# A change to a kernel

A Trainium2 kernel in Tile for eight cores. Each change is traced through the code before it is run; then its result is given, and at the end why.

## The inputs

From the reference program:

~~~python
kernel_name = 'mk_macaron_d1_jaxref_r4_8f3172'
~~~

The reference program's inputs, by name, type and shape, before any split over the cores:

~~~text
L0_attn_x: bfloat16 [2, 1024, 512]
L0_attn_w_qkv: bfloat16 [1536, 512]
L0_attn_w_out: bfloat16 [512, 512]
L0_attn_b_out: bfloat16 [512]
L0_ffn_gate_up_proj: bfloat16 [8, 704, 512]
L0_ffn_down_proj: bfloat16 [8, 512, 352]
L0_ffn_router_w: bfloat16 [8, 512]
~~~

## The kernel

This version passes the check below.

~~~python
from concourse import mybir, bass
from concourse.masks import make_identity, make_upper_triangular
from concourse.libnrt import PhysicalAddress, get_dma_mask_from_physical, logical_to_physical_core_id
from concourse.kernels.custom_comms.operand import DstId, remote_transfer
G8 = [list(range(8))]
BF = mybir.dt.bfloat16
F32 = mybir.dt.float32
I32 = mybir.dt.int32
ACT = mybir.ActivationFunctionType
ALU = mybir.AluOpType
AX = mybir.AxisListType
E, H, D = 8, 352, 512
W = 118
HS = (0, 118, 234)
C = 64
LIMIT = C
SCALE = float(32 ** -0.5)
SAFE = 40.0
UNSAFE_ABOVE = (SAFE / SCALE) ** 2
SHARD = ("core_a", "core_b", "hbm")
def input_shard_spec():
    return {
        "L0_attn_x": ("core_a", ("core_b", "hbm"), None),
        "L0_ffn_gate_up_proj": (SHARD, None, None),
        "L0_ffn_down_proj": (SHARD, None, None),
    }
def engine_split(arm, ranks, per):
    odd = arm.node_id_4 & 1
    base = arm.logical - arm.logical % 8
    ps = logical_to_physical_core_id(arm.logical, odd, trn_type="TRN2")
    taken, res = 0, []
    for r in ranks:
        pd = logical_to_physical_core_id(base + r, odd, trn_type="TRN2")
        free = get_dma_mask_from_physical(ps, pd) & ~taken
        mine = [e for e in range(16) if free >> e & 1][:per]
        assert len(mine) == per, (ps, pd, len(mine))
        m = sum(1 << e for e in mine)
        taken |= m
        res.append((r, PhysicalAddress.from_phys(pd), m))
    return res
def group4_send(tc, cc, sem, src_of, dst_of):
    for arm in tc.SwitchCoreId([mybir.EngineType.Pool]):
        me = arm.logical % 8
        grp = [me // 4 * 4 + i for i in range(4)]
        cc.remote_dma_fused([
            remote_transfer(
                dst_ids=[DstId(rid=pa.rid, pnc=pa.pnc)], dma_engine_mask=m,
                remote_sem=sem.sem, src=src_of(r % 4), dst=dst_of(me % 4))
            for r, pa, m in engine_split(arm, grp, 4)])
def kernel(tc, ins, outs):
    nc = tc.nc
    x_in = ins["L0_attn_x"]
    wqkv, wout, bout = ins["L0_attn_w_qkv"], ins["L0_attn_w_out"], ins["L0_attn_b_out"]
    gup, dpj, rw = ins["L0_ffn_gate_up_proj"], ins["L0_ffn_down_proj"], ins["L0_ffn_router_w"]
    out = outs[0]
    pid = nc.sync.partition_id()
    hg = pid % 4
    with tc.sbuf_pool(name="const", bufs=1) as cp, tc.sbuf_pool(name="work", bufs=2) as wp:
        guT = [cp.tile([128, 8, 4 * 2 * W], BF, name=f"guT{p}") for p in range(3)]
        dpT = [cp.tile([128, 8, 3 * 256], BF, name=f"dpT{i}") for i in range(2)]
        hA = [cp.tile([128, 4, 4, 128], BF, name=f"hA{t}") for t in range(2)]
        oA = [cp.tile([128, 4, 128], BF, name=f"oA{t}") for t in range(2)]
        gath = [cp.tile([128, 8, n], BF, name=f"gath{i}") for i, n in enumerate((512, 256, 256))]
        shared = [t[:] for t in guT + dpT + hA + oA + gath]
        coll_cm = tc.collective(replica_groups=G8, shared_outs=shared, sems=13)
        cc = coll_cm.__enter__()
        S_W, S_H, S_O, S_F, S_P = cc.sems[0:5], cc.sems[5:7], cc.sems[7:9], cc.sems[9:12], cc.sems[12]
        ld_cm = tc.sbuf_pool(name="ld", bufs=1)
        ld = ld_cm.__enter__()
        x0 = cp.tile([128, 2, 512], BF, name="x0")
        gp = [ld.tile([W, 2, 512], BF, name=f"gp{p}") for p in range(3)]
        dp0 = ld.tile([128, 4, 352], BF, name="dp0")
        rw0 = cp.tile([8, 512], BF, name="rw0")
        wq0 = ld.tile([128, 3, 512], BF, name="wq0")
        wo0 = ld.tile([128, 4, 512], BF, name="wo0")
        bo0 = cp.tile([1, 512], BF, name="bo0")
        xv = x_in[0].rearrange("(t p) d -> p t d", p=128)
        gv = gup[0].rearrange("(s h) d -> h s d", s=2)
        nc.sync.dma_start(out=x0[:, 0, :], in_=xv[:, 0, :])
        nc.scalar.dma_start(out=x0[:, 1, :], in_=xv[:, 1, :])
        nc.sync.dma_start(out=gp[0][:], in_=gv[HS[0]:HS[0] + W])
        nc.scalar.dma_start(out=rw0[:], in_=rw[:, :])
        for p in (1, 2):
            nc.sync.dma_start(out=gp[p][:], in_=gv[HS[p]:HS[p] + W])
        nc.sync.dma_start(out=dp0[:], in_=dpj[0].rearrange("(c p) h -> p c h", p=128))
        def late_loads():
            nc.gpsimd.tensor_copy(wq0[0:1, 0, 0:1], gu_mine[1][0:1, 0, 0, 0:1])
            nc.gpsimd.tensor_copy(wo0[0:1, 0, 0:1], gu_mine[1][0:1, 0, 0, 0:1])
            wq_v = wqkv[:, :].rearrange("(s r) d -> r s d", s=3)
            nc.sync.dma_start(out=wq0[:], in_=wq_v[bass.ds(hg * 128, 128)])
            nc.sync.dma_start(out=wo0[:], in_=wout[:, :].rearrange("(c p) d -> p c d", p=128))
            nc.sync.dma_start(out=bo0[:], in_=bout[:].rearrange("(a d) -> a d", a=1))
        ident = cp.tile([128, 128], BF, name="ident")
        make_identity(nc, ident[:])
        triu = cp.tile([128, 128], BF, name="triu")
        make_upper_triangular(nc, triu[:], val=1.0, diag=True)
        iota = cp.tile([128, C], BF, name="iota")
        nc.gpsimd.iota(iota[:], pattern=[[1, C]], base=1, channel_multiplier=0, allow_small_or_imprecise_dtypes=True)
        ones_row = cp.tile([1, 128], BF, name="ones_row")
        nc.vector.memset(ones_row[:], 1.0)
        ones_sq = cp.tile([128, 128], BF, name="ones_sq")
        nc.vector.memset(ones_sq[:], 1.0)
        mhalf = cp.tile([128, 1], F32, name="mhalf")
        nc.vector.memset(mhalf[:], -0.5)
        heads = cp.tile([128, 4], BF, name="heads")
        nc.vector.memset(heads[:], 0.0)
        for h in range(4):
            nc.vector.memset(heads[h * 32:(h + 1) * 32, h:h + 1], 1.0)
        gu_mine = [ld.tile([128, 4, 2, W], BF, name=f"gu_mine{p}") for p in range(3)]
        dp_mine = [ld.tile([128, 3, 256], BF, name=f"dp_mine{i}") for i in range(2)]
        for i in range(2):
            nc.vector.memset(dp_mine[i][:], 0.0)
        wqT = cp.tile([128, 4, 384], BF, name="wqT")
        woT = cp.tile([128, 4, 512], BF, name="woT")
        rwT = cp.tile([128, 4, 8], BF, name="rwT")
        res = [cp.tile([128, 512], F32, name=f"res{t}") for t in range(2)]
        acc = [cp.tile([128, 512], F32, name=f"acc{t}") for t in range(2)]
        fin = [cp.tile([128, 512], BF, name=f"fin{t}") for t in range(2)]
        hT = cp.tile([128, 4, 256], BF, name="hT")
        hs = [cp.tile([128, 512], BF, name=f"h{t}") for t in range(2)]
        cw = [cp.tile([128, 8], F32, name=f"cw{t}") for t in range(2)]
        sel = [cp.tile([128, 8], BF, name=f"sel{t}") for t in range(2)]
        oh = [cp.tile([128, 8, C], BF, name=f"oh{t}") for t in range(2)]
        wo = [cp.tile([128, 8, C], BF, name=f"wo{t}") for t in range(2)]
        ohT = cp.tile([128, 8, 128], BF, name="ohT")
        keep = cp.tile([128, 1], F32, name="keep")
        def norm(src, h):
            st = wp.tile([128, 6], F32, name="bnst")
            nc.vector.bn_stats(out=st[:], in_=src)
            mv = wp.tile([128, 2], F32, name="mv")
            nc.vector.bn_aggr(out=mv[:], in_=st[:])
            ve = wp.tile([128, 1], F32, name="ve")
            nc.vector.tensor_scalar(ve[:], mv[:, 1:2], 1e-5, None, ALU.add)
            rs = wp.tile([128, 1], F32, name="rs")
            nc.gpsimd.tensor_tensor(rs[:], ve[:], mhalf[:], ALU.pow)
            nc.vector.tensor_scalar(h, src, mv[:, 0:1], rs[:], ALU.subtract, ALU.mult)
        def transpose4(dst, h, ps, tag):
            tp = ps.tile([128, 4, 128], BF, tag=tag, name="tph")
            for c in range(4):
                nc.tensor.transpose(tp[:, c, :], h[:, c * 128:(c + 1) * 128], ident[:])
            nc.vector.tensor_copy(dst, tp[:])
        def route(t, src, ps, tag):
            norm(src, hs[t][:])
            transpose4(hT[:, :, t * 128:(t + 1) * 128], hs[t], ps, tag)
            weights = choose(t, ps, tag)
            sp = ps.tile([128, 8], F32, tag=tag, name="sp")
            nc.tensor.matmul(sp[:], triu[:], sel[t][:], start=True, stop=True)
            sl = wp.tile([128, 8], BF, name="sl")
            nc.vector.tensor_tensor(sl[:], sp[:], sel[t][:], ALU.mult)
            nc.vector.tensor_tensor(oh[t][:], iota[:].unsqueeze(1).to_broadcast([128, 8, C]), sl[:].unsqueeze(2).to_broadcast([128, 8, C]), ALU.is_equal)
            weights()
            cwb = wp.tile([128, 8], BF, name="cwb")
            nc.vector.tensor_copy(cwb[:], cw[t][:])
            nc.gpsimd.tensor_tensor(wo[t][:], oh[t][:], cwb[:].unsqueeze(2).to_broadcast([128, 8, C]), ALU.mult)
        def choose(t, ps, tag):
            lp = ps.tile([128, 8], F32, tag=tag, name="lp")
            for c in range(4):
                nc.tensor.matmul(lp[:], hT[:, c, t * 128:(t + 1) * 128], rwT[:, c, :], start=c == 0, stop=c == 3)
            m8 = wp.tile([128, 8], F32, name="m8")
            nc.vector.max(m8[:], lp[:])
            nm = wp.tile([128, 1], F32, name="nm")
            nc.gpsimd.tensor_scalar(nm[:], m8[:, 0:1], -1.0, None, ALU.mult)
            mr = wp.tile([128, 8], F32, name="mr")
            nc.gpsimd.memset(mr[:], 3.0e38)
            nc.vector.tensor_copy(mr[:, 0:2], m8[:, 0:2])
            rp = wp.tile([128, 8], F32, name="rp")
            nc.vector.match_replace(rp[:], mr[:], lp[:], -3.0e38)
            nc.vector.tensor_tensor(sel[t][:], rp[:], lp[:], ALU.not_equal)
            ex = wp.tile([128, 8], F32, name="ex")
            nc.scalar.activation(ex[:], lp[:], ACT.Exp, bias=nm[:])
            def weights():
                sm = wp.tile([128, 1], F32, name="sm")
                nc.vector.scalar_tensor_tensor(ex[:], ex[:], 1.0, sel[t][:], ALU.mult, ALU.mult, accum_out=sm[:])
                rc = wp.tile([128, 1], F32, name="rc")
                nc.vector.reciprocal(rc[:], sm[:])
                nc.vector.tensor_scalar(cw[t][:], ex[:], rc[:], 0.25, ALU.mult, ALU.mult)
            return weights
        def experts(psf, wf, wfb, base, on_sums):
            hg = [wfb.tile([128, 2, 8, C], BF, name=f"hg{c}") for c in range(4)]
            aT = [wfb.tile([128, 3, 2, 128], BF, name=f"aT{i}") for i in range(4)]
            ysb = [[wfb.tile([128, 2, 256], BF, name=f"ysb{i}{j}") for j in range(4)] for i in range(2)]
            np_ = psf.tile([128, 2, 8], F32, tag="y", name="np")
            for t in range(2):
                nc.tensor.matmul(np_[:, t, :], ones_sq[:], sel[t][:], start=True, stop=True)
            for t in range(2):
                for c in range(4):
                    g = psf.tile([128, 8, C], F32, tag="gu", name="g", bufs=4)
                    nc.tensor.matmul(g[:].rearrange("p a b -> p (a b)"), hs[t][:, c * 128:(c + 1) * 128], oh[t][:].rearrange("p a b -> p (a b)"), start=True, stop=True)
                    if c % 2:
                        nc.vector.tensor_copy(hg[c][:, t], g[:])
                    else:
                        nc.scalar.copy(hg[c][:, t], g[:])
            mxc = wf.tile([128, 1], F32, name="mxc")
            nc.vector.tensor_reduce(mxc[:], np_[:].rearrange("p a b -> p (a b)"), AX.X, ALU.max)
            cnt = wf.tile([1, 1], I32, name="cnt")
            nc.vector.tensor_copy(cnt[:], mxc[0:1, :])
            nc.vector.tensor_scalar(keep[:], mxc[:], LIMIT + 0.5, None, ALU.is_le)
            n = nc.values_load(cnt[:], min_val=0, max_val=128)
            with tc.If(n > LIMIT):
                dense_loop(base, wf, psf)
            def down(i, ep):
                y = psf.tile([128, 2, 256], F32, tag="y", name="y")
                for e2 in range(2):
                    e = ep * 2 + e2
                    wd = dpT[i][:, e, :].rearrange("q (p d) -> q p d", p=3)
                    for p in range(3):
                        nc.tensor.matmul(y[:, e2, :], aT[ep][:W, p, e2, :], wd[:W, p, :], start=p == 0, stop=p == 2)
                nc.scalar.copy(ysb[i][ep][:], y[:])
            accp = [psf.tile([128, 2, 256], F32, name=f"accp{t}", bufs=1) for t in range(2)]
            def scatter(i):
                for e in range(E):
                    for t in range(2):
                        r = slice(64 * t, 64 * t + 64)
                        nc.tensor.matmul(accp[t][:, i, :], ohT[r, e, :], ysb[i][e // 2][r, e % 2, :], start=e == 0, stop=e == 7)
            for p in range(3):
                for ep in range(4):
                    hidden(p, ep, lambda c, e: hg[c][:, :, e, :], aT[ep], psf, wf)
                if p == 0:
                    tp = psf.tile([128, 8, 128], BF, tag="y", name="tpo")
                    for t in range(2):
                        for e in range(E):
                            nc.tensor.transpose(tp[64 * t:64 * t + 64, e, :], wo[t][:, e, :], ident[:])
                    nc.scalar.copy(ohT[:], tp[:])
            for i in range(2):
                for ep in range(4):
                    down(i, ep)
            for i in range(2):
                scatter(i)
            on_sums([a[:].rearrange("p a b -> p (a b)") for a in accp])
        def hidden(p, ep, moving, a, psf, wf):
            gu = psf.tile([128, 2, 2, 128], F32, tag="gu", name="gu", bufs=4)
            for e2 in range(2):
                e = ep * 2 + e2
                wg = guT[p][:, e, :].rearrange("q (c s w) -> q c s w", c=4, s=2)
                for s in range(2):
                    for c in range(4):
                        nc.tensor.matmul(gu[:W, s, e2, :], wg[:, c, s, :], moving(c, e), start=c == 0, stop=c == 3)
            th = wf.tile([128, 2, 128], F32, name="th")
            nc.scalar.activation(th[:W], gu[:W, 0], ACT.Tanh, scale=0.5)
            sg = wf.tile([128, 2, 128], F32, name="sg")
            nc.vector.scalar_tensor_tensor(sg[:W], th[:W], 1.0, gu[:W, 0], ALU.add, ALU.mult)
            nc.vector.tensor_tensor(a[:W, p], sg[:W], gu[:W, 1], ALU.mult)
        def dense(t, psf, wf, wfb, on_half):
            aT = [wfb.tile([128, 3, 2, 128], BF, name=f"aD{t}{i}") for i in range(4)]
            for ep in range(4):
                for p in range(3):
                    hidden(p, ep, lambda c, e: hT[:, c, t * 128:(t + 1) * 128], aT[ep], psf, wf)
            for i in range(2):
                cols = slice(i * 256, i * 256 + 256)
                for ep in range(4):
                    y = psf.tile([128, 2, 256], F32, tag="y", name="y")
                    for e2 in range(2):
                        e = ep * 2 + e2
                        wd = dpT[i][:, e, :].rearrange("q (p d) -> q p d", p=3)
                        for p in range(3):
                            nc.tensor.matmul(y[:, e2, :], aT[ep][:W, p, e2, :], wd[:W, p, :], start=p == 0, stop=p == 2)
                    for e2 in range(2):
                        e = ep * 2 + e2
                        dst = fin[t] if e == 7 else res[t]
                        nc.vector.scalar_tensor_tensor(dst[:, cols], y[:, e2, :], cw[t][:, e:e + 1], res[t][:, cols], ALU.mult, ALU.add)
                on_half(t, i)
        def dense_loop(base, wf, psf):
            with tc.For_i(0, E, 1) as e:
                a = wf.tile([128, 3, 256], BF, name="ad", bufs=1)
                for p in range(3):
                    wg = guT[p][:, bass.ds(e, 1), :].rearrange("q a (c s w) -> q (a c) s w", c=4, s=2)
                    gu = psf.tile([128, 2, 256], F32, tag="gu", name="gud", bufs=4)
                    for s in range(2):
                        for c in range(4):
                            nc.tensor.matmul(gu[:W, s, :], wg[:, c, s, :], hT[:, c, :], start=c == 0, stop=c == 3)
                    th = wf.tile([128, 256], F32, name="thd", bufs=1)
                    nc.scalar.activation(th[:W], gu[:W, 0, :], ACT.Tanh, scale=0.5)
                    sg = wf.tile([128, 256], F32, name="sgd", bufs=1)
                    nc.vector.scalar_tensor_tensor(sg[:W], th[:W], 1.0, gu[:W, 0, :], ALU.add, ALU.mult)
                    nc.vector.tensor_tensor(a[:W, p, :], sg[:W], gu[:W, 1, :], ALU.mult)
                for t in range(2):
                    y = psf.tile([128, 2, 256], F32, tag="y", name="yd")
                    for i in range(2):
                        wd = dpT[i][:, bass.ds(e, 1), :].rearrange("q a (p d) -> q (a p) d", p=3)
                        for p in range(3):
                            nc.tensor.matmul(y[:, i, :], a[:W, p, t * 128:(t + 1) * 128], wd[:W, p, :], start=p == 0, stop=p == 2)
                    nc.vector.scalar_tensor_tensor(base[t][:], y[:].rearrange("p a b -> p (a b)"), cw[t][:, bass.ds(e, 1)], base[t][:], ALU.mult, ALU.add)
        hL = [cp.tile([128, 4, 128], BF, name=f"hL{t}") for t in range(2)]
        passed = cc.remote_sem_update_broadcast(S_P).ins
        with (
            tc.psum_pool(name="psf1", bufs=2) as psf,
            tc.sbuf_pool(name="wf1", bufs=3) as wf,
            tc.sbuf_pool(name="wfb1", bufs=1) as wfb,
        ):
            incs = []
            def send(i, dst, src):
                incs.append(cc.remote_dma_broadcast_einops(dst[:], src, remote_sem=S_W[i], repeat="R p f -> S p R f"))
            def gu_piece(p):
                for half in range(2):
                    tp = psf.tile([128, 2, 2, W], BF, tag="gu", name="tpg", bufs=4)
                    for c in range(2):
                        for s in range(2):
                            nc.tensor.transpose(tp[:, c, s, :], gp[p][:, s, (2 * half + c) * 128:(2 * half + c + 1) * 128], ident[:W, :W])
                    nc.scalar.copy(gu_mine[p][:, 2 * half:2 * half + 2], tp[:])
                send(p, guT[p], gu_mine[p][:].rearrange("q c s w -> q (c s w)"))
            gu_piece(0)
            tp = psf.tile([128, 4, 8], BF, tag="y", name="tpr")
            for c in range(4):
                nc.tensor.transpose(tp[:, c, :], rw0[:, c * 128:(c + 1) * 128], ident[:8, :8])
            nc.scalar.copy(rwT[:], tp[:])
            route(0, x0[:, 0, :], psf, "y")
            gu_piece(1)
            route(1, x0[:, 1, :], psf, "y")
            late_loads()
            gu_piece(2)
            for p in range(3):
                tp = psf.tile([128, 4, 128], BF, tag="gu", name="tpd", bufs=4)
                for t in range(4):
                    nc.tensor.transpose(tp[:W, t, :], dp0[:, t, HS[p]:HS[p] + W], ident[:])
                for i in range(2):
                    nc.scalar.copy(dp_mine[i][:W, p, :], tp[:W, 2 * i:2 * i + 2, :])
            for i in range(2):
                nc.vector.memset(dp_mine[i][0:2, 2, :], 0.0)
                send(3 + i, dpT[i], dp_mine[i][:].rearrange("q p d -> q (p d)"))
            for i in range(5):
                cc.wait_inc(S_W[i], incs[i], acquire=[(guT + dpT)[i][:]])
            cc.wait_inc(S_P, passed.remote_sem_inc(), acquire=[t[:] for t in hA + oA])
            for t in range(2):
                nc.gpsimd.tensor_copy(res[t][:], x0[:, t, :])
            def first_sums(sums):
                with tc.manual_schedule(engines={mybir.EngineType.DVE}):
                    def add(t):
                        nc.vector.scalar_tensor_tensor(acc[t][:], sums[t], keep[:], res[t][:], ALU.mult, ALU.add)
                    def stats(t):
                        st = wf.tile([128, 6], F32, name="bnst1")
                        nc.vector.bn_stats(out=st[:], in_=acc[t][:])
                        mv = wf.tile([128, 2], F32, name="mv1")
                        nc.vector.bn_aggr(out=mv[:], in_=st[:])
                        ve = wf.tile([128, 1], F32, name="ve1")
                        nc.vector.tensor_scalar(ve[:], mv[:, 1:2], 1e-5, None, ALU.add)
                        rs = wf.tile([128, 1], F32, name="rs1")
                        nc.gpsimd.tensor_tensor(rs[:], ve[:], mhalf[:], ALU.pow)
                        return mv, rs
                    def scaled(t, mv, rs):
                        h = wf.tile([128, 512], BF, name="hln")
                        nc.vector.tensor_scalar(h[:], acc[t][:], mv[:, 0:1], rs[:], ALU.subtract, ALU.mult)
                        return h
                    def spread(t, h):
                        tp = psf.tile([128, 4, 128], BF, tag="y", name="tph")
                        for c in range(4):
                            nc.tensor.transpose(tp[:, c, :], h[:, c * 128:(c + 1) * 128], ident[:])
                        nc.scalar.copy(hL[t][:], tp[:])
                        src = hL[t][:].rearrange("p c t -> p (c t)")
                        group4_send(tc, cc, S_H[t], lambda r: src, lambda m: hA[t][:, m].rearrange("p c t -> p (c t)"))
                        cc.wait_inc(S_H[t], 16, acquire=[hA[t][:]])
                    add(0)
                    st0 = stats(0)
                    add(1)
                    h0 = scaled(0, *st0)
                    st1 = stats(1)
                    h1 = scaled(1, *st1)
                    spread(0, h0)
                    spread(1, h1)
            experts(psf, wf, wfb, res, first_sums)
            for c in range(4):
                tp = psf.tile([128, 7, 128], BF, tag="gu", name="tpw", bufs=4)
                for s in range(3):
                    nc.tensor.transpose(tp[:, s, :], wq0[:, s, c * 128:(c + 1) * 128], ident[:])
                for s in range(4):
                    nc.tensor.transpose(tp[:, 3 + s, :], wo0[:, s, c * 128:(c + 1) * 128], ident[:])
                nc.scalar.copy(wqT[:, c, :], tp[:, 0:3].rearrange("p a b -> p (a b)"))
                nc.scalar.copy(woT[:, c, :], tp[:, 3:7].rearrange("p a b -> p (a b)"))
        ld_cm.__exit__(None, None, None)
        qT = cp.tile([128, 2, 512], BF, name="qT")
        kT = cp.tile([128, 2, 512], BF, name="kT")
        va = cp.tile([128, 8, 4, 33], BF, name="va")
        nc.vector.memset(va[:, :, :, 32:33], 1.0)
        oT = [cp.tile([128, 4, 128], BF, name=f"oT{t}") for t in range(2)]
        def project(t, ps):
            pp = ps.tile([128, 512], F32, tag="o", name="pp")
            nc.tensor.matmul(pp[:], ones_row[:], bo0[:], start=True, stop=False)
            for g in range(4):
                nc.tensor.matmul(pp[:], oA[t][:, g, :], woT[:, g, :], start=False, stop=g == 3)
            nc.vector.tensor_tensor(res[t][:], pp[:], acc[t][:], ALU.add)
            norm(res[t][:], hs[t][:])
            transpose4(hT[:, :, t * 128:(t + 1) * 128], hs[t], ps, "o")
        with (
            tc.psum_pool(name="pso", bufs=2) as pso,
            tc.sbuf_pool(name="wa", bufs=2) as wa,
        ):
            pss_cm = tc.psum_pool(name="pss", bufs=3)
            pss = pss_cm.__enter__()
            banks = {}
            def qk_half(t, i, cs=range(4)):
                if 0 in cs:
                    banks[t, i] = pso.tile([128, 512], F32, tag="o", name="qk")
                ps = banks[t, i]
                for c in cs:
                    nc.tensor.matmul(ps[:], wqT[:, c, i * 128:(i + 1) * 128], hA[t][:, :, c, :], start=c == 0, stop=c == 3)
                if 3 in cs:
                    if i:
                        nc.scalar.copy(kT[:, t], ps[:])
                    else:
                        nc.vector.tensor_copy(qT[:, t], ps[:])
            def v_half(t, jj, ms=range(2)):
                if 0 in ms:
                    banks[t, 2 + jj] = pso.tile([128, 2, 128], F32, tag="o", name="vp")
                ps = banks[t, 2 + jj]
                for m in ms:
                    for c in range(4):
                        nc.tensor.matmul(ps[:, m, :], hA[t][:, 2 * jj + m, c, :], wqT[:, c, 256:384], start=c == 0, stop=c == 3)
                if 1 in ms:
                    nc.scalar.copy(va[:, t * 4 + 2 * jj:t * 4 + 2 * jj + 2, :, 0:32], ps[:].rearrange("p a (h d) -> p a h d", h=4))
            extra = {
                0: lambda: (qk_half(0, 1), qk_half(0, 0), v_half(0, 0), v_half(0, 1)),
                1: lambda: qk_half(1, 1, (0, 1)),
                2: lambda: qk_half(1, 1, (2, 3)),
                3: lambda: v_half(1, 0, (0,)),
                4: lambda: v_half(1, 0, (1,)),
                5: lambda: v_half(1, 1, (0,)),
                6: lambda: v_half(1, 1, (1,)),
                9: lambda: qk_half(1, 0, (0,)),
                10: lambda: qk_half(1, 0, (1,)),
                11: lambda: qk_half(1, 0, (2,)),
                12: lambda: qk_half(1, 0, (3,)),
                20: lambda: totals(0),
                23: lambda: joined(0, 0),
                24: lambda: joined(0, 1),
                25: lambda: joined(0, 2),
                26: lambda: (joined(0, 3), hand_over(0)),
                30: lambda: project(0, pso),
            }
            osb = [wa.tile([128, 8, 2, 4, 2, 33], BF, name=f"osb{q}", bufs=1) for q in range(2)]
            ow = [wa.tile([128, 8, 4, 128], BF, name=f"ow{q}", bufs=1) for q in range(2)]
            em = {}
            def maxes(qc, kh, hp, qt):
                if (qc, kh, hp) not in em:
                    em[qc, kh, hp] = (wa.tile([128, 4, 2, 4], F32, name="mx", bufs=4), wa.tile([128, 4, 2, 4], F32, name="em", bufs=4))
                mx, e = em[qc, kh, hp]
                sms = []
                for h2 in range(2):
                    r = (hp * 2 + h2) * 32
                    sm = pss.tile([128, 4, 128], F32, tag="sm", name="sm")
                    nc.tensor.matmul(sm[:].rearrange("p a b -> p (a b)"), qT[r:r + 32, qc, qt * 128:(qt + 1) * 128], kT[r:r + 32, kh, :], start=True, stop=True)
                    sms.append(sm)
                for h2 in range(2):
                    nc.vector.tensor_reduce(mx[:, qt, h2, :], sms[h2][:], AX.X, ALU.max)
            def exps(qc, kt, hp):
                s = []
                for h2 in range(2):
                    r = (hp * 2 + h2) * 32
                    s.append(pss.tile([128, 512], F32, tag="s", name="s"))
                    nc.tensor.matmul(s[h2][:], kT[r:r + 32, kt // 4, kt % 4 * 128:kt % 4 * 128 + 128], qT[r:r + 32, qc, :], start=True, stop=True)
                p = [wa.tile([128, 512], BF, name=f"p{h2}", bufs=5) for h2 in range(2)]
                return s, p
            def pv(qc, kt, hp, p):
                o = pso.tile([128, 4, 2, 33], F32, tag="o", name="o")
                for qt in range(4):
                    for h2 in range(2):
                        nc.tensor.matmul(o[:, qt, h2, :], p[h2][:, qt * 128:(qt + 1) * 128], va[:, kt, hp * 2 + h2, :], start=True, stop=True)
                nc.scalar.copy(osb[qc][:, kt, hp], o[:])
            def weigh(qc, kt, hp, eng):
                ob = osb[qc][:, kt, hp]
                w = wa.tile([128, 4, 2], F32, name="w", bufs=6)
                eng.tensor_tensor(w[:], ob[:, :, :, 32], em[qc, kt // 4, hp][1][:, :, :, kt % 4], ALU.mult)
                dst = ow[qc][:, kt].rearrange("p t (h d) -> p t h d", h=4)[:, :, hp * 2:hp * 2 + 2, :]
                eng.tensor_tensor(dst, ob[:, :, :, 0:32], w[:].unsqueeze(3).to_broadcast([128, 4, 2, 32]), ALU.mult)
            prs = [wa.tile([128, 4, 128], F32, name=f"prs{q}", bufs=1) for q in range(2)]
            def totals(qc):
                lt = wa.tile([128, 4, 4], F32, name="lt")
                for hp in range(2):
                    nc.vector.tensor_reduce(lt[:, :, 2 * hp:2 * hp + 2], osb[qc][:, :, hp, :, :, 32].rearrange("p k t h -> p t h k"), AX.X, ALU.add)
                rl = wa.tile([128, 4, 4], F32, name="rl")
                nc.vector.reciprocal(rl[:], lt[:])
                rx = wa.tile([128, 4, 4, 32], BF, name="rx")
                nc.gpsimd.tensor_copy(rx[:], rl[:].unsqueeze(3).to_broadcast([128, 4, 4, 32]))
                pr = pso.tile([128, 4, 128], F32, tag="o", name="prl")
                for qt in range(4):
                    nc.tensor.matmul(pr[:, qt, :], rx[:, qt].rearrange("p h d -> p (h d)"), ident[:], start=True, stop=True)
                nc.scalar.copy(prs[qc][:], pr[:])
            def joined(qc, qt):
                pj = pso.tile([128, 128], F32, tag="o", name="pj")
                for kt in range(8):
                    nc.tensor.matmul(pj[:], ow[qc][:, kt, qt, :], ident[:], start=kt == 0, stop=kt == 7)
                nc.vector.tensor_tensor(oT[qc][:, qt], pj[:], prs[qc][:, qt], ALU.mult)
            def hand_over(qc):
                group4_send(tc, cc, S_O[qc], lambda r: oT[qc][:, r, :], lambda m: oA[qc][:, m, :])
                cc.wait_inc(S_O[qc], 16, acquire=[oA[qc][:]])
            def exp_max(qc, kh, hp):
                mx, e = em[qc, kh, hp]
                nc.scalar.activation(e[:], mx[:], ACT.Exp, scale=-SCALE)
            lag = []
            def drain(n):
                while len(lag) > n:
                    qc, kt, hp, p = lag.pop(0)
                    pv(qc, kt, hp, p)
                    g, j = qc * 2 + kt // 4, kt % 4
                    if hp == 1:
                        if g > 0:
                            weigh((g - 1) // 2, (g - 1) % 2 * 4 + j, 1, nc.gpsimd)
                    else:
                        weigh(qc, kt, hp, nc.gpsimd)
                        if (qc, kt) == (1, 7):
                            for k in range(4, 8):
                                weigh(1, k, 1, nc.vector)
            with tc.manual_schedule(engines={mybir.EngineType.PE, mybir.EngineType.Activation}):
                step = 0
                for qc in range(2):
                    for kh in range(2):
                        for hp in (1, 0):
                            for j in range(4):
                                extra.pop(step, lambda: None)()
                                s, p = exps(qc, kh * 4 + j, hp)
                                maxes(qc, kh, 1 - hp, j)
                                for h2 in range(2):
                                    nc.scalar.activation(p[h2][:], s[h2][:], ACT.Exp, scale=SCALE)
                                lag.append((qc, kh * 4 + j, hp, p))
                                if step % 4 == 1 and step > 4:
                                    exp_max((step - 2) // 16, (step - 2) // 8 % 2, (step - 2) // 4 % 2)
                                drain(2)
                                step += 1
                exp_max(1, 1, 1)
                drain(0)
            pss_cm.__exit__(None, None, None)
            totals(1)
            for qt in range(4):
                joined(1, qt)
            hand_over(1)
            project(1, pso)
            ov = out[:, :, :].rearrange("b s d -> (b s) d").rearrange("(r t p) d -> p r t d", p=128, t=2)
            with (
                tc.psum_pool(name="psf2", bufs=2) as psf,
                tc.sbuf_pool(name="wf2", bufs=3) as wf,
                tc.sbuf_pool(name="wfb2", bufs=1) as wfb,
            ):
                def spread(k, t, cols, eng):
                    inc = cc.remote_dma_broadcast_einops(gath[k][:], fin[t][:, cols], remote_sem=S_F[k], repeat="R p f -> S p R f")
                    cc.wait_inc(S_F[k], inc, acquire=[gath[k][:]])
                    eng.dma_start(out=ov[:, :, t, cols], in_=gath[k][:])
                def on_half(t, i):
                    if t == 1:
                        spread(1 + i, 1, slice(i * 256, i * 256 + 256), nc.scalar if i else nc.sync)
                    elif i == 1:
                        spread(0, 0, slice(0, 512), nc.sync)
                for t in range(2):
                    choose(t, pso, "o")()
                    dense(t, psf, wf, wfb, on_half)
        coll_cm.__exit__(None, None, None)
~~~

## The check

Each version is built for the chip and then run in the instruction-level simulator with its race detector on. The run must end, and the outputs must be finite and agree with the reference within bounds. A version can fail by a data race, a semaphore race, a deadlock, NaN or inf, wrong values, a read of memory that it has not written, or a refusal by the build. The simulator fills memory that was never written with NaN and refuses most reads of bytes that still belong to an earlier tile. Tile gives a tile its slot at its first write; tiles of one tag take their slots in the order in which the code first writes them, while other ready work may be reordered; a deadlock over slots is found when the kernel is built.

## Change 1, to the kernel above

~~~diff
--- before.py
+++ after.py
@@ -15,8 +15,9 @@
 C = 64
 LIMIT = C
 SCALE = float(32 ** -0.5)
-SAFE = 40.0
+SAFE = 60.0
 UNSAFE_ABOVE = (SAFE / SCALE) ** 2
+UNSAFE_OP = ALU.is_gt
 SHARD = ("core_a", "core_b", "hbm")
 def input_shard_spec():
     return {
@@ -67,13 +68,13 @@
         S_W, S_H, S_O, S_F, S_P = cc.sems[0:5], cc.sems[5:7], cc.sems[7:9], cc.sems[9:12], cc.sems[12]
         ld_cm = tc.sbuf_pool(name="ld", bufs=1)
         ld = ld_cm.__enter__()
-        x0 = cp.tile([128, 2, 512], BF, name="x0")
+        x0 = ld.tile([128, 2, 512], BF, name="x0")
         gp = [ld.tile([W, 2, 512], BF, name=f"gp{p}") for p in range(3)]
         dp0 = ld.tile([128, 4, 352], BF, name="dp0")
-        rw0 = cp.tile([8, 512], BF, name="rw0")
+        rw0 = ld.tile([8, 512], BF, name="rw0")
         wq0 = ld.tile([128, 3, 512], BF, name="wq0")
         wo0 = ld.tile([128, 4, 512], BF, name="wo0")
-        bo0 = cp.tile([1, 512], BF, name="bo0")
+        bo0 = ld.tile([1, 512], BF, name="bo0")
         xv = x_in[0].rearrange("(t p) d -> p t d", p=128)
         gv = gup[0].rearrange("(s h) d -> h s d", s=2)
         nc.sync.dma_start(out=x0[:, 0, :], in_=xv[:, 0, :])
@@ -115,14 +116,15 @@
         rwT = cp.tile([128, 4, 8], BF, name="rwT")
         res = [cp.tile([128, 512], F32, name=f"res{t}") for t in range(2)]
         acc = [cp.tile([128, 512], F32, name=f"acc{t}") for t in range(2)]
+        b_bc = ld.tile([128, 512], F32, name="b_bc")
         fin = [cp.tile([128, 512], BF, name=f"fin{t}") for t in range(2)]
         hT = cp.tile([128, 4, 256], BF, name="hT")
         hs = [cp.tile([128, 512], BF, name=f"h{t}") for t in range(2)]
         cw = [cp.tile([128, 8], F32, name=f"cw{t}") for t in range(2)]
         sel = [cp.tile([128, 8], BF, name=f"sel{t}") for t in range(2)]
-        oh = [cp.tile([128, 8, C], BF, name=f"oh{t}") for t in range(2)]
-        wo = [cp.tile([128, 8, C], BF, name=f"wo{t}") for t in range(2)]
-        ohT = cp.tile([128, 8, 128], BF, name="ohT")
+        oh = [ld.tile([128, 8, C], BF, name=f"oh{t}") for t in range(2)]
+        wo = [ld.tile([128, 8, C], BF, name=f"wo{t}") for t in range(2)]
+        ohT = ld.tile([128, 8, 128], BF, name="ohT")
         keep = cp.tile([128, 1], F32, name="keep")
         def norm(src, h):
             st = wp.tile([128, 6], F32, name="bnst")
@@ -175,7 +177,7 @@
                 nc.vector.reciprocal(rc[:], sm[:])
                 nc.vector.tensor_scalar(cw[t][:], ex[:], rc[:], 0.25, ALU.mult, ALU.mult)
             return weights
-        def experts(psf, wf, wfb, base, on_sums):
+        def experts(psf, wf, wfb, base, gathered, on_sums):
             hg = [wfb.tile([128, 2, 8, C], BF, name=f"hg{c}") for c in range(4)]
             aT = [wfb.tile([128, 3, 2, 128], BF, name=f"aT{i}") for i in range(4)]
             ysb = [[wfb.tile([128, 2, 256], BF, name=f"ysb{i}{j}") for j in range(4)] for i in range(2)]
@@ -186,10 +188,11 @@
                 for c in range(4):
                     g = psf.tile([128, 8, C], F32, tag="gu", name="g", bufs=4)
                     nc.tensor.matmul(g[:].rearrange("p a b -> p (a b)"), hs[t][:, c * 128:(c + 1) * 128], oh[t][:].rearrange("p a b -> p (a b)"), start=True, stop=True)
-                    if c % 2:
+                    if t and c % 2:
                         nc.vector.tensor_copy(hg[c][:, t], g[:])
                     else:
                         nc.scalar.copy(hg[c][:, t], g[:])
+            gathered()
             mxc = wf.tile([128, 1], F32, name="mxc")
             nc.vector.tensor_reduce(mxc[:], np_[:].rearrange("p a b -> p (a b)"), AX.X, ALU.max)
             cnt = wf.tile([1, 1], I32, name="cnt")
@@ -308,18 +311,19 @@
             route(1, x0[:, 1, :], psf, "y")
             late_loads()
             gu_piece(2)
-            for p in range(3):
-                tp = psf.tile([128, 4, 128], BF, tag="gu", name="tpd", bufs=4)
-                for t in range(4):
-                    nc.tensor.transpose(tp[:W, t, :], dp0[:, t, HS[p]:HS[p] + W], ident[:])
+            def down_pieces():
+                for p in range(3):
+                    tp = psf.tile([128, 4, 128], BF, tag="gu", name="tpd", bufs=4)
+                    for t in range(4):
+                        nc.tensor.transpose(tp[:W, t, :], dp0[:, t, HS[p]:HS[p] + W], ident[:])
+                    for i in range(2):
+                        nc.scalar.copy(dp_mine[i][:W, p, :], tp[:W, 2 * i:2 * i + 2, :])
                 for i in range(2):
-                    nc.scalar.copy(dp_mine[i][:W, p, :], tp[:W, 2 * i:2 * i + 2, :])
-            for i in range(2):
-                nc.vector.memset(dp_mine[i][0:2, 2, :], 0.0)
-                send(3 + i, dpT[i], dp_mine[i][:].rearrange("q p d -> q (p d)"))
-            for i in range(5):
-                cc.wait_inc(S_W[i], incs[i], acquire=[(guT + dpT)[i][:]])
-            cc.wait_inc(S_P, passed.remote_sem_inc(), acquire=[t[:] for t in hA + oA])
+                    nc.vector.memset(dp_mine[i][0:2, 2, :], 0.0)
+                    send(3 + i, dpT[i], dp_mine[i][:].rearrange("q p d -> q (p d)"))
+                for i in range(5):
+                    cc.wait_inc(S_W[i], incs[i], acquire=[(guT + dpT)[i][:]])
+                cc.wait_inc(S_P, passed.remote_sem_inc(), acquire=[t[:] for t in hA + oA])
             for t in range(2):
                 nc.gpsimd.tensor_copy(res[t][:], x0[:, t, :])
             def first_sums(sums):
@@ -356,7 +360,12 @@
                     h1 = scaled(1, *st1)
                     spread(0, h0)
                     spread(1, h1)
-            experts(psf, wf, wfb, res, first_sums)
+            experts(psf, wf, wfb, res, down_pieces, first_sums)
+            bp = psf.tile([128, 512], F32, tag="y", name="bp")
+            nc.tensor.matmul(bp[:], ones_row[:], bo0[:], start=True, stop=True)
+            nc.scalar.copy(b_bc[:], bp[:])
+            for t in range(2):
+                nc.gpsimd.tensor_tensor(acc[t][:], acc[t][:], b_bc[:], ALU.add)
             for c in range(4):
                 tp = psf.tile([128, 7, 128], BF, tag="gu", name="tpw", bufs=4)
                 for s in range(3):
@@ -373,11 +382,11 @@
         oT = [cp.tile([128, 4, 128], BF, name=f"oT{t}") for t in range(2)]
         def project(t, ps):
             pp = ps.tile([128, 512], F32, tag="o", name="pp")
-            nc.tensor.matmul(pp[:], ones_row[:], bo0[:], start=True, stop=False)
             for g in range(4):
-                nc.tensor.matmul(pp[:], oA[t][:, g, :], woT[:, g, :], start=False, stop=g == 3)
+                nc.tensor.matmul(pp[:], oA[t][:, g, :], woT[:, g, :], start=g == 0, stop=g == 3)
             nc.vector.tensor_tensor(res[t][:], pp[:], acc[t][:], ALU.add)
             norm(res[t][:], hs[t][:])
+        def turned(t, ps):
             transpose4(hT[:, :, t * 128:(t + 1) * 128], hs[t], ps, "o")
         with (
             tc.psum_pool(name="pso", bufs=2) as pso,
@@ -386,6 +395,75 @@
             pss_cm = tc.psum_pool(name="pss", bufs=3)
             pss = pss_cm.__enter__()
             banks = {}
+            sq = wa.tile([128, 2, 2, 512], BF, name="sq", bufs=1)
+            oS = wa.tile([128, 2, 512], BF, name="oS", bufs=1)
+            nc.gpsimd.memset(oS[:], 0.0)
+            red = wa.tile([128, 2, 4], BF, name="red", bufs=1)
+            flag = wa.tile([4, 1], BF, name="flag", bufs=1)
+            unsafe = wa.tile([1, 1], I32, name="unsafe", bufs=1)
+            def norms():
+                ps = pso.tile([128, 2, 8, 4], F32, tag="o", name="nrm")
+                for i in range(2):
+                    for j in range(8):
+                        nc.tensor.matmul(ps[:, i, j, :], sq[:, i, j // 4, j % 4 * 128:j % 4 * 128 + 128], heads[:], start=True, stop=True)
+                nc.vector.tensor_reduce(red[:], ps[:].rearrange("p i j h -> p i h j"), AX.X, ALU.max)
+            def bounds():
+                ps = pso.tile([4, 2, 128], BF, tag="o", name="nrmT")
+                for i in range(2):
+                    nc.tensor.transpose(ps[:, i, :], red[:, i, :], ident[:])
+                top = wa.tile([4, 2], F32, name="top", bufs=1)
+                nc.vector.tensor_reduce(top[:], ps[:], AX.X, ALU.max)
+                prod = wa.tile([4, 1], F32, name="prod", bufs=1)
+                nc.vector.tensor_tensor(prod[:], top[:, 0:1], top[:, 1:2], ALU.mult)
+                nc.vector.tensor_scalar(flag[:], prod[:], UNSAFE_ABOVE, None, UNSAFE_OP)
+            def verdict():
+                ps = pso.tile([1, 1], F32, tag="o", name="vd")
+                nc.tensor.matmul(ps[:], ones_sq[0:4, 0:1], flag[:], start=True, stop=True)
+                nc.vector.tensor_copy(unsafe[:], ps[:])
+            def exact():
+                n = nc.values_load(unsafe[:], min_val=0, max_val=4)
+                qf = qT[:].rearrange("p t q -> p (t q)")
+                with tc.If(n > 0):
+                    with tc.For_i(0, 8, 1) as qt:
+                        osl = wa.tile([128, 128], BF, name="osl", bufs=1)
+                        qx = wa.tile([128, 128], BF, name="sqx", bufs=1)
+                        nc.vector.tensor_copy(qx[:], qf[:, bass.ds(qt * 128, 128)])
+                        for h in range(4):
+                            r = slice(h * 32, h * 32 + 32)
+                            ss = [pss.tile([128, 4, 128], F32, tag="s", name="ss") for _ in range(2)]
+                            mx = wa.tile([128, 8], F32, name="smx", bufs=1)
+                            for kh in range(2):
+                                nc.tensor.matmul(ss[kh][:].rearrange("p a b -> p (a b)"), qx[r, :], kT[r, kh, :], start=True, stop=True)
+                                nc.vector.tensor_reduce(mx[:, 4 * kh:4 * kh + 4], ss[kh][:], AX.X, ALU.max)
+                            nb = wa.tile([128, 8], F32, name="snb", bufs=1)
+                            nc.vector.tensor_scalar(nb[:], mx[:], -SCALE, None, ALU.mult)
+                            pe = wa.tile([128, 8, 128], BF, name="spe", bufs=1)
+                            lj = wa.tile([128, 8], F32, name="slj", bufs=1)
+                            for k in range(8):
+                                nc.scalar.activation(pe[:, k, :], ss[k // 4][:, k % 4, :], ACT.Exp, bias=nb[:, k:k + 1], scale=SCALE, accum_out=lj[:, k:k + 1])
+                            low = wa.tile([128, 1], F32, name="slow", bufs=1)
+                            nc.vector.tensor_reduce(low[:], nb[:], AX.X, ALU.min)
+                            rel = wa.tile([128, 8], F32, name="srel", bufs=1)
+                            nc.vector.tensor_scalar(rel[:], nb[:], low[:], -1.0, ALU.subtract, ALU.mult)
+                            nc.scalar.activation(rel[:], rel[:], ACT.Exp)
+                            tot = wa.tile([128, 1], F32, name="stot", bufs=1)
+                            nc.vector.scalar_tensor_tensor(rel[:], rel[:], 1.0, lj[:], ALU.mult, ALU.mult, accum_out=tot[:])
+                            nc.vector.reciprocal(tot[:], tot[:])
+                            nc.vector.tensor_scalar(rel[:], rel[:], tot[:], None, ALU.mult)
+                            for k in range(8):
+                                nc.vector.tensor_scalar(pe[:, k, :], pe[:, k, :], rel[:, k:k + 1], None, ALU.mult)
+                            tp = pss.tile([128, 8, 128], BF, tag="sm", name="stp")
+                            for k in range(8):
+                                nc.tensor.transpose(tp[:, k, :], pe[:, k, :], ident[:])
+                            pT = wa.tile([128, 8, 128], BF, name="spT", bufs=1)
+                            nc.vector.tensor_copy(pT[:], tp[:])
+                            ov_ = pss.tile([128, 32], F32, tag="sm", name="sov")
+                            for k in range(8):
+                                nc.tensor.matmul(ov_[:], pT[:, k, :], va[:, k, h, 0:32], start=k == 0, stop=k == 7)
+                            nc.vector.tensor_copy(osl[:, h * 32:h * 32 + 32], ov_[:])
+                        tp = pss.tile([128, 128], BF, tag="sm", name="sot")
+                        nc.tensor.transpose(tp[:], osl[:], ident[:])
+                        nc.vector.tensor_copy(oS[:].rearrange("p t q -> p (t q)")[:, bass.ds(qt * 128, 128)], tp[:])
             def qk_half(t, i, cs=range(4)):
                 if 0 in cs:
                     banks[t, i] = pso.tile([128, 512], F32, tag="o", name="qk")
@@ -397,6 +475,8 @@
                         nc.scalar.copy(kT[:, t], ps[:])
                     else:
                         nc.vector.tensor_copy(qT[:, t], ps[:])
+                    src = (kT if i else qT)[:, t]
+                    nc.gpsimd.tensor_tensor(sq[:, i, t], src, src, ALU.mult)
             def v_half(t, jj, ms=range(2)):
                 if 0 in ms:
                     banks[t, 2 + jj] = pso.tile([128, 2, 128], F32, tag="o", name="vp")
@@ -418,12 +498,17 @@
                 10: lambda: qk_half(1, 0, (1,)),
                 11: lambda: qk_half(1, 0, (2,)),
                 12: lambda: qk_half(1, 0, (3,)),
+                14: norms,
+                15: bounds,
+                16: verdict,
+                19: exact,
                 20: lambda: totals(0),
-                23: lambda: joined(0, 0),
-                24: lambda: joined(0, 1),
-                25: lambda: joined(0, 2),
-                26: lambda: (joined(0, 3), hand_over(0)),
-                30: lambda: project(0, pso),
+                21: lambda: joined(0, 0),
+                22: lambda: joined(0, 1),
+                23: lambda: joined(0, 2),
+                24: lambda: (joined(0, 3), hand_over(0)),
+                28: lambda: project(0, pso),
+                31: lambda: turned(0, pso),
             }
             osb = [wa.tile([128, 8, 2, 4, 2, 33], BF, name=f"osb{q}", bufs=1) for q in range(2)]
             ow = [wa.tile([128, 8, 4, 128], BF, name=f"ow{q}", bufs=1) for q in range(2)]
@@ -468,7 +553,7 @@
                 rl = wa.tile([128, 4, 4], F32, name="rl")
                 nc.vector.reciprocal(rl[:], lt[:])
                 rx = wa.tile([128, 4, 4, 32], BF, name="rx")
-                nc.gpsimd.tensor_copy(rx[:], rl[:].unsqueeze(3).to_broadcast([128, 4, 4, 32]))
+                nc.vector.tensor_copy(rx[:], rl[:].unsqueeze(3).to_broadcast([128, 4, 4, 32]))
                 pr = pso.tile([128, 4, 128], F32, tag="o", name="prl")
                 for qt in range(4):
                     nc.tensor.matmul(pr[:, qt, :], rx[:, qt].rearrange("p h d -> p (h d)"), ident[:], start=True, stop=True)
@@ -479,6 +564,9 @@
                     nc.tensor.matmul(pj[:], ow[qc][:, kt, qt, :], ident[:], start=kt == 0, stop=kt == 7)
                 nc.vector.tensor_tensor(oT[qc][:, qt], pj[:], prs[qc][:, qt], ALU.mult)
             def hand_over(qc):
+                n = nc.values_load(unsafe[:], engines=[mybir.EngineType.Pool], min_val=0, max_val=4)
+                with tc.If(n > 0):
+                    nc.gpsimd.tensor_copy(oT[qc][:].rearrange("p a b -> p (a b)"), oS[:, qc])
                 group4_send(tc, cc, S_O[qc], lambda r: oT[qc][:, r, :], lambda m: oA[qc][:, m, :])
                 cc.wait_inc(S_O[qc], 16, acquire=[oA[qc][:]])
             def exp_max(qc, kh, hp):
@@ -522,6 +610,7 @@
                 joined(1, qt)
             hand_over(1)
             project(1, pso)
+            turned(1, pso)
             ov = out[:, :, :].rearrange("b s d -> (b s) d").rearrange("(r t p) d -> p r t d", p=128, t=2)
             with (
                 tc.psum_pool(name="psf2", bufs=2) as psf,
~~~

### Trace

1. The hunks, in order.
 - SAFE goes from 40 to 60, and `UNSAFE_OP = ALU.is_gt` is added.
 - x0, rw0, bo0, oh, wo and ohT move from `cp` to `ld`. `b_bc` (2048 B) is new in `ld`.
 - `experts` takes a `gathered` callback. Odd `c` copies of t=0 go to ScalarE.
 - The down-projection transposes (tag "gu"), sends S_W[3:5] and all S_W and S_P waits become `down_pieces`, called inside `experts`.
 - The bias is broadcast into b_bc through a "y" bank and added to acc. `project` loses its bias matmul, and its transpose becomes `turned`.
 - sq, oS, red, flag and unsafe are new in `wa`, with `norms`, `bounds`, `verdict` and `exact` (tags "o", "s", "sm").
 - `qk_half` gains a square on GpSimd.
 - The `extra` table gets new steps 14, 15, 16 and 19. `joined` moves from 23..26 to 21..24, `project` from 30 to 28, `turned` is at 31.
 - rx is copied on VectorE. `hand_over` gains a Pool `If`. `turned(1, pso)` is added.

2. Moves into `ld`. Does any reader run after `ld_cm.__exit__`? x0 is last read by the `res` copies, rw0 by the `rwT` transposes, bo0 by `bp`, oh and wo by `experts`, and ohT by `scatter`. All are traced before the exit. `project` no longer reads bo0. This closes.

3. Space in the attention and dense phase, in bytes.
 - cp: shared tiles 96512, constants 1216, wqT/woT/rwT 7232, res and acc 8192, fin/hT/hs 6144, cw/sel/keep 160, hL 2048, qT/kT/va/oT 8256. The total is 129760.
 - work: 13 names × 2 × 32 = 832.
 - wa: osb 16896, ow 16384, mx and em 1024, p 10240, w 192, prs 4096, lt and rl 256, rx 2048, which is 51136. The new tiles are sq 4096, oS 2048, five small ones 160, osl and sqx 512, spe and spT 4096, six small ones 192, which is 11104.
 - wf2 6144, wfb2 12288.
 The sum is 211264. The Trainium skill's SBUF page gives about 208 KiB usable. The former total was 210400, so the growth is 864 bytes. It fits, with about 1500 bytes to spare.

4. The `ld` phase. ld holds 36128 bytes. With cp, work, wfb1 (22528) and wf1 (13376) the sum is 202624, which fits.

5. `down_pieces`. Are the weights waited for before use? `gathered()` comes before `dense_loop` and before `hidden`, the first readers of guT and dpT. The S_P wait comes before `group4_send`, the first sender into hA. `incs` has three entries from `gu_piece` and two from the loop, so `incs[i]` for i=0..4 exists. The "gu" tiles `g` are evacuated by ScalarE or VectorE with no need of the later "tpd" tiles. This closes.

6. Bias. `acc + b_bc` is traced after `stats` and `scaled` read acc, so the first norm still sees no bias, and `project` adds acc with the bias in it. `start=g == 0` now opens the group, as the Trainium skill's PSUM page requires of a group's first matmul. GpSimd reads b_bc and acc, both SBUF. The algebra is unchanged.

7. Squares and norms. Which steps write sq? Step 0 writes (i=1,t=0) and (i=0,t=0), step 2 writes (1,1), step 12 writes (0,1). `norms` at 14 reads all four. Its output is 2×8×4 fp32 = 256 B, one bank. `heads` is initialised over all 128 partitions. `bounds` transposes [128,4] into [4,128], `verdict` contracts 4 partitions, and `unsafe` is written at 16, before `exact` at 19. The threshold is (60/0.17678)² ≈ 115200, and exp(60) ≈ 1e26 fits fp32 and bf16. This closes.

8. Banks. pss holds "s" and "sm" at three each and pso two, eight in all. `exact` uses two "s" tiles per head and single "sm" tiles in turn. At step 19 the `s` tiles of step 18 have already had their Exp traced, so no cycle shows. GpSimd touches only SBUF in oS, sq and oT. How the builder treats the `If` inside the manual order of PE and Activation is not printed.

9. `totals(0)` at step 20. It reads osb[0], which pv writes. Each step appends one entry and then runs `drain(2)`, so step s pops the entry of step s−2. Entry 15, the last with qc=0, pops at 17. This closes.

10. `joined(0, 0)` at step 21. It reads `ow[qc][:, kt, qt, :]` for kt=0..7, all 128 columns. Who writes the columns of hp=1 (64..127)? For hp=1, `drain` runs `weigh((g - 1) // 2, (g - 1) % 2 * 4 + j, 1, nc.gpsimd)` when it pops an entry with `hp == 1` of the next group.
 - First group: entries 8..11 (qc=0, kh=1, hp=1) have g=1 and weigh kt=0..3; they pop at steps 10..13.
 - Second: entries 16..19 (qc=1, kh=0, hp=1) have g=2 and weigh (0, 4+j, 1). Entry 16 pops at the end of step 18 (kt=4), entry 17 at 19 (kt=5), entry 18 at 20 (kt=6), entry 19 at 21 (kt=7).

11. Is kt=7 written ahead of the read? The loop body starts with `extra.pop(step, lambda: None)()` and ends with `drain(2)`. At step 21, `joined(0, 0)` is therefore traced first, and `weigh(0, 7, 1)` only after it. The other writer, `weigh(qc, kt, hp, nc.gpsimd)`, covers hp=0 only, and the VectorE loop covers qc=1 only. No memset of ow exists. So the kt=7 matmul reads ow[0][:, 7, 0, 64:128] with no earlier write in that tile.

12. Could ordering rescue it? Dependencies follow traced accesses, so the later write becomes a write after this read and must wait for it. The PE order is also fixed by `manual_schedule`. The unwritten read occurs on every schedule. The former step 23 lay after the drain of step 21, which is why the earlier table was sound. `joined(0, 1)` at 22 already follows that drain.

13. The rest. `hand_over(0)` at 24 has oS zeroed by memset and unsafe written. `project(0)` at 28 and `turned(0)` at 31 follow in order, with `hs[0]` written in between. `turned(1)` precedes `choose`. These close.

14. Weighing. The certain fault is the read of 64 unwritten columns of ow[0] at step 21, met on every schedule. The bytes are either NaN from never-written memory or bytes of an earlier tile, and the check counts both as a read of unwritten memory. Lesser risks are the `If` within the manual order and the thin space margin. The forecast is a read of unwritten memory.

Verdict before the run: it reads memory that it has not written, or goes out of bounds (chance of passing: 5 in 100).

### Result

The version read memory that it had not written, or went out of bounds.

~~~text
concourse.bass_interp.WorkerFailure: Worker process crashed during simulation: 1 (exit code 1), 2 (exit code 1), 3 (exit code 1), 4 (exit code 1), 5 (exit code 1), 6 (exit code 1), 7 (exit code 1), 8 (exit code 1)
Worker 1 raised RuntimeError: Attempt to read data for sbuf tensor ow0_2026 (id: 161) accessed memory that's potentially conflicting with
- b_bc_174 (line 119, id: 46)
(The other workers' errors are in this exception's `raised`, and on stderr.)
~~~

## Trying a fix

Steps 10 and 11 found this fault: `ow0_2026` (id 161) is the `ow[0]` that `joined(0, 0)` reads at step 21, before `weigh` fills kt=7. Its unwritten bytes still belong to `b_bc_174` (id 46). Starting at step 22 supplies the missing write.

~~~diff
--- before.py
+++ after.py
@@ -504,6 +504,5 @@
                 19: exact,
                 20: lambda: totals(0),
-                21: lambda: joined(0, 0),
-                22: lambda: joined(0, 1),
+                22: lambda: (joined(0, 0), joined(0, 1)),
                 23: lambda: joined(0, 2),
                 24: lambda: (joined(0, 3), hand_over(0)),
~~~

Entry 19 is drained at the end of step 21, so every column of `ow[0]` is written in the code before both `joined` calls of step 22. Tile bytes do not change. The new risk is two `pj` tiles in succession on the two "o" slots, but each is released by its own `tensor_tensor` on VectorE. `hand_over(0)` stays at 24 and `project(0)` at 28. A fault later in the run, hidden so far, remains possible but less likely. Chance of passing: 87 in 100.

The patched version passed the check.

The run confirms that starting both `joined` calls at step 22 passes the check; the patched version was not run on a chip. This cures the fault: the last slice is written before it is read. It gives up only the separate, earlier place of `joined(0, 0)`; `hand_over(0)` stays at 24. Calling `joined(0, 0)` behind `drain(2)` in step 21 is another place to mend. No hunk of the change was tested alone.

## Why change 1 failed

The rule that decides comes from the check's text: most reads of bytes that still belong to an earlier tile are refused, and the message shows that this one is. A write traced behind the read must wait for that read, so it cannot supply them. In the kernel before the change `joined(0, 0)` stood at step 23, after the drain of step 21, and that distance alone protected the read.

A chip would be harmed too (not run): by the code's order the matmul adds leftover bytes into `pj` and so into `oT[0]`.

The trace in hindsight. Steps 10, 11 and 12 decided it. The message adds the previous owner of the bytes, which step 14 left open between never-written and earlier-tile memory. The space totals of steps 3 and 4 recount to 211264 and 202624. Step 8 left open how the builder treats the `If` within the manual order; the patched version keeps `exact` and the space use, so the check accepts both there, which shows nothing about a chip.

To carry over. When a consumer is moved earlier in a step table, compare its place inside the step with the step at which a lagged queue emits the last slice it reads, for every slice and half.
